# Rotary embedding of queries and keys: half-sum moved from GpSimd to VectorE for the odd half-projections

A Trainium2 kernel in raw Bass, reviewed for correctness before it was run.

## The reference

~~~python
import numpy as np
import jax
import jax.numpy as jnp
def _softmax(x, axis=-1):
    return jax.nn.softmax(x, axis=axis)
def _gelu(x):
    return jax.nn.gelu(x, approximate=True)
def _silu(x):
    return jax.nn.silu(x)
def _sigmoid(x):
    return jax.nn.sigmoid(x)
def _layernorm(x, axis=-1, eps=1e-05):
    m = jnp.mean(x, axis=axis, keepdims=True)
    v = jnp.var(x, axis=axis, keepdims=True)
    return (x - m) / jnp.sqrt(v + eps)
def _scatter_add(tgt, idx, src, axis=0):
    return tgt.at[idx].add(src)
def _segment_sum(src, seg, n):
    return jax.ops.segment_sum(src, seg, n)
kernel_name = 'mk_sandwich_d1_jaxref_r8_f1924f'
def setup_inputs(seed: int=0):
    np.random.seed(seed)
    _w = jnp.asarray
    def _L0_attn_setup():
        import jax, jax.numpy as jnp
        import numpy as np
        B, T, C = (2, 256, 128)
        N_HEAD = 16
        HEAD_DIM = C // N_HEAD
        ATTN_MODE = 'local'
        LOCAL_ATTN_CTX = 32
        def build_mask(n, attn_mode, local_attn_ctx):
            i = jnp.arange(n)[:, None]
            j = jnp.arange(n)[None, :]
            causal = j <= i
            if attn_mode == 'all':
                return causal
            if attn_mode == 'local':
                return causal & (j >= i - local_attn_ctx)
            if attn_mode == 'strided':
                return causal & (j % local_attn_ctx == 0)
            raise ValueError(attn_mode)
        key = jax.random.key(seed)
        k1, k2, k3 = jax.random.split(key, 3)
        s = 0.02
        return {'x': jax.random.normal(k1, (B, T, C), dtype=jnp.float32), 'W_attn': jax.random.normal(k2, (C, 3 * C), dtype=jnp.float32) * s, 'b_attn': jnp.zeros((3 * C,), dtype=jnp.float32), 'W_proj': jax.random.normal(k3, (C, C), dtype=jnp.float32) * s, 'b_proj': jnp.zeros((C,), dtype=jnp.float32)}
    _L0_attn_in = _L0_attn_setup()
    def _L0_ffn_setup():
        import jax, jax.numpy as jnp
        import numpy as np
        DIM = 128
        DEPTH = 6
        HEADS = 16
        DIM_HEAD = 64
        WINDOW = 32
        INNER = HEADS * DIM_HEAD
        DIM_INNER = int(DIM * 4 * 2 / 3)
        QK_SCALE = 8.0
        def shift_tokens(t):
            a, s = jnp.split(t, 2, -1)
            s = jnp.pad(s, ((0, 0), (1, 0), (0, 0)))[:, :-1]
            return jnp.concatenate([a, s], -1)
        def l2norm(t):
            return t / jnp.maximum(jnp.linalg.norm(t, axis=-1, keepdims=True), 1e-12)
        def rotate_half(x):
            x1, x2 = jnp.split(x, 2, -1)
            return jnp.concatenate([-x2, x1], -1)
        def rotary_tables(n):
            half = jnp.arange(0, DIM_HEAD, 2, dtype=jnp.float32)
            inv_freq = 1.0 / 10000.0 ** (half / DIM_HEAD)
            t = jnp.arange(n, dtype=jnp.float32)
            freqs = t[:, None] * inv_freq[None, :]
            freqs = jnp.concatenate([freqs, freqs], -1)
            base_scale = (half + 0.4 * DIM_HEAD) / (1.4 * DIM_HEAD)
            power = (t - n // 2) / (WINDOW // 2)
            scale = base_scale[None, :] ** power[:, None]
            scale = jnp.concatenate([scale, scale], -1)
            return (freqs, scale)
        def local_attention(q, k, v):
            b, h, n, d = q.shape
            w = WINDOW
            nw = n // w
            bq = q.reshape(b, h, nw, w, d)
            bk = k.reshape(b, h, nw, w, d)
            bv = v.reshape(b, h, nw, w, d)
            def look(t):
                p = jnp.pad(t, ((0, 0), (0, 0), (1, 0), (0, 0), (0, 0)))
                return jnp.concatenate([p[:, :, :nw], p[:, :, 1:]], axis=3)
            bk2, bv2 = (look(bk), look(bv))
            seq = jnp.arange(n).reshape(nw, w)
            seq_p = jnp.pad(seq, ((1, 0), (0, 0)), constant_values=-1)
            jt = jnp.concatenate([seq_p[:nw], seq_p[1:]], axis=1)
            it = seq[:, :, None]
            jb = jt[:, None, :]
            mask = (it < jb) | (it > jb + w) | (jb == -1)
            sim = jnp.einsum('bhwie,bhwje->bhwij', bq, bk2) * QK_SCALE
            sim = jnp.where(mask, -jnp.finfo(sim.dtype).max, sim)
            attn = jax.nn.softmax(sim, -1)
            out = jnp.einsum('bhwij,bhwje->bhwie', attn, bv2)
            return out.reshape(b, h, n, d)
        def attn_layer(x, Wqkv, qs, ksc, Wo):
            b, n, _ = x.shape
            qkv = x @ Wqkv
            q, k, v = jnp.split(qkv, 3, -1)
            sh = lambda t: t.reshape(b, n, HEADS, DIM_HEAD).transpose(0, 2, 1, 3)
            q, k, v = (sh(q), sh(k), sh(v))
            q = l2norm(q) * qs
            k = l2norm(k) * ksc
            freqs, scale = rotary_tables(n)
            cos, sin = (jnp.cos(freqs), jnp.sin(freqs))
            q = q * cos * scale + rotate_half(q) * sin * scale
            inv = 1.0 / scale
            k = k * cos * inv + rotate_half(k) * sin * inv
            out = local_attention(q, k, v)
            out = out.transpose(0, 2, 1, 3).reshape(b, n, INNER)
            return out @ Wo
        def ffn_layer(x, g, bln, W1, b1, W2, b2):
            mu = x.mean(-1, keepdims=True)
            var = ((x - mu) ** 2).mean(-1, keepdims=True)
            xn = (x - mu) / jnp.sqrt(var + 1e-05) * g + bln
            hg = xn @ W1 + b1
            a, gate = jnp.split(hg, 2, -1)
            return a * jax.nn.gelu(gate, approximate=False) @ W2 + b2
        key = jax.random.key(seed)
        ks = jax.random.split(key, 8)
        B, N = (2, 256)
        init = lambda k, shape: jax.random.normal(k, shape, jnp.float32) * 0.02
        return {'x': jax.random.normal(ks[0], (B, N, DIM), jnp.float32), 'Wqkv': init(ks[1], (DEPTH, DIM, 3 * INNER)), 'q_scale': jnp.ones((DEPTH, DIM_HEAD), jnp.float32), 'k_scale': jnp.ones((DEPTH, DIM_HEAD), jnp.float32), 'Wo': init(ks[2], (DEPTH, INNER, DIM)), 'ln_g': jnp.ones((DEPTH, DIM), jnp.float32), 'ln_b': jnp.zeros((DEPTH, DIM), jnp.float32), 'W1': init(ks[3], (DEPTH, DIM, 2 * DIM_INNER)), 'b1': jnp.zeros((DEPTH, 2 * DIM_INNER), jnp.float32), 'W2': init(ks[4], (DEPTH, DIM_INNER, DIM)), 'b2': jnp.zeros((DEPTH, DIM), jnp.float32)}
    _L0_ffn_in = _L0_ffn_setup()
    _d = {'L0_attn_x': _L0_attn_in['x'], 'L0_attn_W_attn': _L0_attn_in['W_attn'], 'L0_attn_b_attn': _L0_attn_in['b_attn'], 'L0_attn_W_proj': _L0_attn_in['W_proj'], 'L0_attn_b_proj': _L0_attn_in['b_proj'], 'L0_ffn_Wqkv': _L0_ffn_in['Wqkv'], 'L0_ffn_q_scale': _L0_ffn_in['q_scale'], 'L0_ffn_k_scale': _L0_ffn_in['k_scale'], 'L0_ffn_Wo': _L0_ffn_in['Wo'], 'L0_ffn_ln_g': _L0_ffn_in['ln_g'], 'L0_ffn_ln_b': _L0_ffn_in['ln_b'], 'L0_ffn_W1': _L0_ffn_in['W1'], 'L0_ffn_b1': _L0_ffn_in['b1'], 'L0_ffn_W2': _L0_ffn_in['W2'], 'L0_ffn_b2': _L0_ffn_in['b2']}
    _x0 = _d['L0_attn_x']
    _d['L0_attn_x'] = jax.random.normal(jax.random.fold_in(jax.random.key(seed), 1), (2, 1024, 128), dtype=_x0.dtype)
    del _x0
    return _d
def reference(L0_attn_x, L0_attn_W_attn, L0_attn_b_attn, L0_attn_W_proj, L0_attn_b_proj, L0_ffn_Wqkv, L0_ffn_q_scale, L0_ffn_k_scale, L0_ffn_Wo, L0_ffn_ln_g, L0_ffn_ln_b, L0_ffn_W1, L0_ffn_b1, L0_ffn_W2, L0_ffn_b2):
    def _L0_attn_ref(x, W_attn, b_attn, W_proj, b_proj):
        import jax, jax.numpy as jnp
        import numpy as np
        B, T, C = (2, 256, 128)
        N_HEAD = 16
        HEAD_DIM = C // N_HEAD
        ATTN_MODE = 'local'
        LOCAL_ATTN_CTX = 32
        def build_mask(n, attn_mode, local_attn_ctx):
            i = jnp.arange(n)[:, None]
            j = jnp.arange(n)[None, :]
            causal = j <= i
            if attn_mode == 'all':
                return causal
            if attn_mode == 'local':
                return causal & (j >= i - local_attn_ctx)
            if attn_mode == 'strided':
                return causal & (j % local_attn_ctx == 0)
            raise ValueError(attn_mode)
        b, t, c = x.shape
        qkv = x @ W_attn + b_attn
        q, k, v = jnp.split(qkv, 3, axis=-1)
        def heads(a):
            return a.reshape(b, t, N_HEAD, HEAD_DIM).transpose(0, 2, 1, 3)
        q, k, v = (heads(q), heads(k), heads(v))
        scale = 1.0 / np.sqrt(HEAD_DIM)
        scores = jnp.einsum('bhtd,bhsd->bhts', q, k) * scale
        mask = build_mask(t, ATTN_MODE, LOCAL_ATTN_CTX)
        scores = jnp.where(mask[None, None], scores, -jnp.inf)
        attn = jax.nn.softmax(scores, axis=-1)
        out = jnp.einsum('bhts,bhsd->bhtd', attn, v)
        out = out.transpose(0, 2, 1, 3).reshape(b, t, c)
        return out @ W_proj + b_proj
    def _L0_ffn_ref(x, Wqkv, q_scale, k_scale, Wo, ln_g, ln_b, W1, b1, W2, b2):
        import jax, jax.numpy as jnp
        import numpy as np
        DIM = 128
        DEPTH = 6
        HEADS = 16
        DIM_HEAD = 64
        WINDOW = 32
        INNER = HEADS * DIM_HEAD
        DIM_INNER = int(DIM * 4 * 2 / 3)
        QK_SCALE = 8.0
        def shift_tokens(t):
            a, s = jnp.split(t, 2, -1)
            s = jnp.pad(s, ((0, 0), (1, 0), (0, 0)))[:, :-1]
            return jnp.concatenate([a, s], -1)
        def l2norm(t):
            return t / jnp.maximum(jnp.linalg.norm(t, axis=-1, keepdims=True), 1e-12)
        def rotate_half(x):
            x1, x2 = jnp.split(x, 2, -1)
            return jnp.concatenate([-x2, x1], -1)
        def rotary_tables(n):
            half = jnp.arange(0, DIM_HEAD, 2, dtype=jnp.float32)
            inv_freq = 1.0 / 10000.0 ** (half / DIM_HEAD)
            t = jnp.arange(n, dtype=jnp.float32)
            freqs = t[:, None] * inv_freq[None, :]
            freqs = jnp.concatenate([freqs, freqs], -1)
            base_scale = (half + 0.4 * DIM_HEAD) / (1.4 * DIM_HEAD)
            power = (t - n // 2) / (WINDOW // 2)
            scale = base_scale[None, :] ** power[:, None]
            scale = jnp.concatenate([scale, scale], -1)
            return (freqs, scale)
        def local_attention(q, k, v):
            b, h, n, d = q.shape
            w = WINDOW
            nw = n // w
            bq = q.reshape(b, h, nw, w, d)
            bk = k.reshape(b, h, nw, w, d)
            bv = v.reshape(b, h, nw, w, d)
            def look(t):
                p = jnp.pad(t, ((0, 0), (0, 0), (1, 0), (0, 0), (0, 0)))
                return jnp.concatenate([p[:, :, :nw], p[:, :, 1:]], axis=3)
            bk2, bv2 = (look(bk), look(bv))
            seq = jnp.arange(n).reshape(nw, w)
            seq_p = jnp.pad(seq, ((1, 0), (0, 0)), constant_values=-1)
            jt = jnp.concatenate([seq_p[:nw], seq_p[1:]], axis=1)
            it = seq[:, :, None]
            jb = jt[:, None, :]
            mask = (it < jb) | (it > jb + w) | (jb == -1)
            sim = jnp.einsum('bhwie,bhwje->bhwij', bq, bk2) * QK_SCALE
            sim = jnp.where(mask, -jnp.finfo(sim.dtype).max, sim)
            attn = jax.nn.softmax(sim, -1)
            out = jnp.einsum('bhwij,bhwje->bhwie', attn, bv2)
            return out.reshape(b, h, n, d)
        def attn_layer(x, Wqkv, qs, ksc, Wo):
            b, n, _ = x.shape
            qkv = x @ Wqkv
            q, k, v = jnp.split(qkv, 3, -1)
            sh = lambda t: t.reshape(b, n, HEADS, DIM_HEAD).transpose(0, 2, 1, 3)
            q, k, v = (sh(q), sh(k), sh(v))
            q = l2norm(q) * qs
            k = l2norm(k) * ksc
            freqs, scale = rotary_tables(n)
            cos, sin = (jnp.cos(freqs), jnp.sin(freqs))
            q = q * cos * scale + rotate_half(q) * sin * scale
            inv = 1.0 / scale
            k = k * cos * inv + rotate_half(k) * sin * inv
            out = local_attention(q, k, v)
            out = out.transpose(0, 2, 1, 3).reshape(b, n, INNER)
            return out @ Wo
        def ffn_layer(x, g, bln, W1, b1, W2, b2):
            mu = x.mean(-1, keepdims=True)
            var = ((x - mu) ** 2).mean(-1, keepdims=True)
            xn = (x - mu) / jnp.sqrt(var + 1e-05) * g + bln
            hg = xn @ W1 + b1
            a, gate = jnp.split(hg, 2, -1)
            return a * jax.nn.gelu(gate, approximate=False) @ W2 + b2
        for i in range(DEPTH):
            x = attn_layer(shift_tokens(x), Wqkv[i], q_scale[i], k_scale[i], Wo[i]) + x
            x = ffn_layer(shift_tokens(x), ln_g[i], ln_b[i], W1[i], b1[i], W2[i], b2[i]) + x
        return x
    x = L0_attn_x
    x = x + _layernorm(_L0_attn_ref(_layernorm(x, axis=-1), L0_attn_W_attn, L0_attn_b_attn, L0_attn_W_proj, L0_attn_b_proj), axis=-1)
    x = x + _layernorm(_L0_ffn_ref(_layernorm(x, axis=-1), L0_ffn_Wqkv, L0_ffn_q_scale, L0_ffn_k_scale, L0_ffn_Wo, L0_ffn_ln_g, L0_ffn_ln_b, L0_ffn_W1, L0_ffn_b1, L0_ffn_W2, L0_ffn_b2), axis=-1)
    return x
_drawn_inputs = setup_inputs
def setup_inputs(seed=0):
    import zlib
    import numpy as np
    out = dict(_drawn_inputs(seed))
    spreads = {'L0_attn_b_attn': (0.0, 0.1),
     'L0_attn_b_proj': (0.0, 0.1),
     'L0_ffn_q_scale': (1.0, 0.6),
     'L0_ffn_k_scale': (1.0, 0.6),
     'L0_ffn_ln_g': (1.0, 0.6),
     'L0_ffn_ln_b': (0.0, 0.8),
     'L0_ffn_b1': (0.0, 0.8),
     'L0_ffn_b2': (0.0, 0.1)}
    factors = {'L0_ffn_W1': 4.384, 'L0_ffn_W2': 4.117}
    for name, (base, spread) in spreads.items():
        noise = np.random.default_rng([zlib.crc32(name.encode()), seed]).standard_normal(out[name].shape)
        drawn = base * np.exp(spread * noise) if base else spread * noise
        out[name] = jnp.asarray(drawn.astype(out[name].dtype))
    for name, factor in factors.items():
        out[name] = (out[name] * factor).astype(out[name].dtype)
    return out
~~~

## The kernel before

This version passed the check below.

Parts that the change does not touch are left out, as marked.

~~~python
import concourse.bass as bass
from concourse import mybir
from contextlib import ExitStack
B, N, C, P = 2, 1024, 128, 128
TILES = B * N // P
PER_SEQ = N // P
DEPTH, HEADS, WIN = 6, 16, 32
D = 64
DA = C // HEADS
INNER = HEADS * D
FF = int(C * 4 * 2 / 3)
KEYS = WIN + P
HALF = P // 2
SPAN = HALF + WIN
FF_CHUNKS = [(0, 128), (128, 128), (256, FF - 256)]
CHUNKS = HEADS // 2
ROWS = 32
PER_ROW = ROWS // DA
SUPER = 4
SUPERS = TILES // SUPER
HB = 8 * D
PAR = 9
EPS = 1e-5
QK_AT, V_AT = [0, 1, 2, 4], [3, 5]
COLUMN = [0, INNER, HB, 2 * INNER, INNER + HB, 2 * INNER + HB]
def build(nc, x, Wa, ba, Wp, bp, Wqkv, Wo, scales, W1, W2, par, rope, ident, identb, mask, select, out):
    f32, f32r, bf16 = mybir.dt.float32, mybir.dt.float32r, mybir.dt.bfloat16
    ALU, ACT, AX = mybir.AluOpType, mybir.ActivationFunctionType, mybir.AxisListType
    ctx = ExitStack()
    with ctx:
        def sb(name, shape, dt=f32):
            return ctx.enter_context(nc.sbuf_tensor(name, shape, dt))
        def sem(name):
            return ctx.enter_context(nc.semaphore(name))
        x_nat = sb("x_nat", [P, TILES, C])
        nat2 = sb("nat2", [P, 2, TILES, C])
        y_nat, ln_nat = nat2[:, 0], nat2[:, 1]
        xA = sb("xA", [C, TILES + 1, P + 1])
        xB = sb("xB", [C, TILES + 1, P + 1])
        w_hi = sb("w_hi", [C, 3 * INNER], f32r)
        w_lo = sb("w_lo", [C, 3 * INNER], f32r)
        wo = sb("wo", [P, CHUNKS, C])
        w1 = sb("w1", [C, 2 * FF])
        w2 = sb("w2", [P, 3, C])
        vec = sb("vec", [P, PAR])
        scl = sb("scl", [P, 4, D])
        rope0 = sb("rope0", [P, 4, PER_SEQ, D])
        ropeL = sb("ropeL", [P, 4, TILES, D])
        idf = sb("idf", [P, P])
        idb = sb("idb", [P, P], mybir.dt.uint16)
        sel = sb("sel", [P, PER_ROW])
        bias_c = sb("bias_c", [P, 3])
        bias_q = sb("bias_q", [P, 1])
        msk = sb("msk", [P, TILES, SPAN], mybir.dt.uint16)
        vspace = sb("vspace", [P, 4 * INNER])
        vw = vspace[0:SPAN, :].rearrange("p (r h c) -> p r h c", r=2, h=2)
        at = [0]
        def first_only(columns):
            at[0] += columns
            return vspace[:, at[0] - columns:at[0]]
        wa = first_only(3 * C)
        bias_p = first_only(C)
# ... lines 63 to 73 left out
        follows = sb("follows", [P, TILES])
        half_neg = sb("half_neg", [P, TILES])
        xs = sb("xs", [C, 2, P], f32r)
        xs_lo = sb("xs_lo", [C, 2, P], f32r)
        n2 = sb("n2", [P, 2, 8, 2])
        n2c = sb("n2c", [P, 2, 8])
        rn = sb("rn", [P, 2, 8])
        tc_ = sb("tc_", [P, 2, HB])
        ts_ = sb("ts_", [P, 2, HB])
        tsum = sb("tsum", [P, 2, HB])
        w_nat = sb("w_nat", [P, 2, HB])
        qT = sb("qT", [P, 2, 8, P])
# ... lines 86 to 95 left out
        xf = shared[:, used:used + 2 * SUPER * P].rearrange("p (a t q) -> p a t q", a=2, t=SUPER)
        used += 2 * SUPER * P
        xn = sb("xn", [P, SUPER, C])
        xnT = sb("xnT", [C, 2, SUPER * P])
        gl = shared[:, used:used + 2 * SUPER * P].rearrange("p (a q) -> p a q", a=2)
        hid = shared[:, 0:2 * 3 * SUPER * P].rearrange("p (a i q) -> p a i q", a=2, i=3)
        stats = sb("stats", [P, TILES, 6])
        mv = sb("mv", [P, TILES, 2])
        veps = sb("veps", [P, TILES])
        rstd = sb("rstd", [P, TILES])
        bank = [ctx.enter_context(nc.psum_tensor(f"bank{i}", [P, 512], f32)) for i in range(8)]
        PJ, SB, OB, YB = bank[0:2], bank[2:4], bank[5], bank[7]
        RING = {4: bank[4], 6: bank[6]}
        S1, QKV = (bank[2:4], bank[0:2]), bank[7]
        PROB1, PT1 = (prob[:, :, :], prob1), (pT[:, :, :], pT1)
        phase = sem("phase")
        x_in = [sem(f"x_in{s}") for s in range(SUPERS)]
        c_loaded = sem("c_loaded")
        scl_loaded, qkv_loaded, wo_loaded = sem("scl_loaded"), sem("qkv_loaded"), sem("wo_loaded")
        ffn_loaded = sem("ffn_loaded")
        edge = sem("edge")
        init_done = sem("init_done")
        rope_ready = sem("rope_ready")
        w_split, w_rest = sem("w_split"), sem("w_rest")
        n_eps, n_pow, n_norm, n_step = sem("n_eps"), sem("n_pow"), sem("n_norm"), sem("n_step")
        lnT_full, lnT_free = sem("lnT_full"), sem("lnT_free")
        a_bias, a_xs, a_pj = sem("a_bias"), sem("a_xs"), sem("a_pj")
        a_q, a_k, a_v, a_prev, a_keys = sem("a_q"), sem("a_k"), sem("a_v"), sem("a_prev"), sem("a_keys")
        a_s, a_max, a_p = sem("a_s"), sem("a_max"), sem("a_p")
        a_pt_full, a_pt_evac, a_pv = sem("a_pt_full"), sem("a_pt_evac"), sem("a_pv")
        a_seen, a_before = [sem("a_seen0"), sem("a_seen1")], [sem("a_before0"), sem("a_before1")]
        a_linv, a_o, a_ot_full, a_ot_evac = sem("a_linv"), sem("a_o"), sem("a_ot_full"), sem("a_ot_evac")
        a_wo, a_y = sem("a_wo"), sem("a_y")
        xs_ready, xs_rest = sem("xs_ready"), sem("xs_rest")
        pj_ready, pj_act, pj_dve = sem("pj_ready"), sem("pj_act"), sem("pj_dve")
        n2_ready, n2c_ready = sem("n2_ready"), sem("n2c_ready")
        pool_step, w_ready = sem("pool_step"), sem("w_ready")
        tp_full, tp_free, prev_ready = sem("tp_full"), sem("tp_free"), sem("prev_ready")
        s_ready, max_ready, p_ready = sem("s_ready"), sem("max_ready"), sem("p_ready")
        pt_full, pt_evac, pv_done = sem("pt_full"), sem("pt_evac"), sem("pv_done")
        v_seen = [sem("v_seen0"), sem("v_seen1")]
        v_prev = [sem("v_prev0"), sem("v_prev1")]
        linv_ready, o_evac = sem("linv_ready"), sem("o_evac")
        ot_full, ot_evac = sem("ot_full"), sem("ot_evac")
        wo_done, y_free = sem("wo_done"), sem("y_free")
        f_x, f_t1, f_st, f_eps, f_pow, f_xn, f_t2, f_xnT = (sem(n) for n in (
            "f_x", "f_t1", "f_st", "f_eps", "f_pow", "f_xn", "f_t2", "f_xnT"))
        f_gate, f_act, f_up, f_hid, f_down, f_out = (sem(n) for n in (
            "f_gate", "f_act", "f_up", "f_hid", "f_down", "f_out"))
        out_ready, out_stored = sem("out_ready"), sem("out_stored")
        CONSTS = 16 * 9
        def at_least(eng, s, value):
            if not (isinstance(value, int) and value <= 0):
                eng.wait_ge(s, value)
        def begin(eng, k):
            at_least(eng, phase, 4 * k)
        def end(eng):
            eng.drain().then_inc(phase, 1)
        T1, T2, GATE, UP, DOWN = bank[0:2], bank[6], (bank[2], bank[4]), (bank[3], bank[5]), bank[7]
        def tiles(eng, tile, close, base):
            tile(base, 0, 0, True, False)
            tile(base + 1, 1, 1, False, False)
            with eng.Fori(1, TILES // 2 - 1) as i:
                tile(base + i * 2, i * 2, 0, False, False)
                tile(base + i * 2 + 1, i * 2 + 1, 1, False, False)
            tile(base + TILES - 2, TILES - 2, 0, False, False)
            tile(base + TILES - 1, TILES - 1, 1, False, True)
            close(base + TILES - 1, TILES - 1, 1)
        def layers(eng, layer):
            layer(0, False)
            with eng.Fori(1, DEPTH - 1) as l:
                layer(l, False)
            layer(DEPTH - 1, True)
        def seen(t, p):
            return t * 16 + (32 if p == 0 else 16)
        def prev_in(t, p):
            return t * 8 + (0 if p == 0 else 8)
        block = ctx.enter_context(nc.Block())
        @block.sync
        def _(eng):
            for s in range(SUPERS):
                eng.dma_start(x_nat[:, s * SUPER:(s + 1) * SUPER, :],
                              x[s * SUPER * P:(s + 1) * SUPER * P, :].rearrange("(t p) c -> p t c", p=P)
                              ).then_inc(x_in[s], 16)
            for dst, src in ((idf[:, :], ident), (idb[:, :], identb), (wa, Wa), (wp, Wp),
                             (bias_c[:, :], ba), (bias_p, bp), (msk[:, :, :], mask),
                             (rope0[:, :, :, :], rope), (sel[:, :], select)):
                eng.dma_start(dst, src).then_inc(c_loaded, 16)
            def move_first(t, p, last=False):
                eng.wait_ge(a_v, t + 1)
# ... lines 186 to 229 left out
                    eng.wait_ge(wo_done, 2 * TILES * (l + 1))
                    eng.dma_start(wo[:, :, :], Wo[l + 1, :, :].rearrange("(i p) c -> p i c", p=P)).then_inc(wo_loaded, 16)
                    eng.wait_ge(f_out, SUPERS * (l + 1))
                    eng.dma_start(w1[:, :], W1[l + 1, :, :]).then_inc(ffn_loaded, 16)
                    eng.dma_start(w2[:, :, :], W2[l + 1, :, :].rearrange("(i p) c -> p i c", p=P)).then_inc(ffn_loaded, 16)
                    eng.dma_start(vec[:, :], par[l + 1, :, :]).then_inc(ffn_loaded, 16)
            for s in range(SUPERS):
                eng.wait_ge(out_ready, s + 1)
                eng.dma_start(out[s * SUPER * P:(s + 1) * SUPER * P, :].rearrange("(t p) c -> p t c", p=P),
                              x_nat[:, s * SUPER:(s + 1) * SUPER, :]).then_inc(out_stored, 16)
            eng.wait_ge(out_stored, 16 * SUPERS)
        @block.gpsimd
        def _(eng):
            def pow_norm(k, g):
                eng.wait_ge(n_eps, k * SUPERS + g + 1)
                nc.gpsimd.tensor_tensor(rstd[:, g * SUPER:(g + 1) * SUPER], veps[:, g * SUPER:(g + 1) * SUPER],
                                        half_neg[:, 0:SUPER], ALU.pow).then_inc(n_pow, 1)
            nc.gpsimd.memset(half_neg[:, :], -0.5).then_inc(init_done, 1)
            nc.gpsimd.memset(follows[:, :], 1.0).then_inc(init_done, 1)
            nc.gpsimd.memset(vw1[0:WIN, 0, 0, :], 0.0).then_inc(init_done, 1)
            nc.gpsimd.memset(xA[:, :, :], 0.0).then_inc(init_done, 1)
            eng.wait_ge(init_done, 4)
            nc.gpsimd.memset(follows[:, 0:TILES:PER_SEQ], 0.0).then_inc(init_done, 1)
            pow_norm(0, 0)
            pow_norm(0, 1)
            nc.gpsimd.memset(kT[:, :, :, :], 0.0).then_inc(init_done, 1)
            pow_norm(0, 2)
            pow_norm(0, 3)
            nc.gpsimd.memset(xB[:, :, :], 0.0).then_inc(init_done, 1)
            nc.gpsimd.memset(w_nat[:, :, :], 0.0).then_inc(init_done, 1)
            nc.gpsimd.memset(n2[:, :, :, :], 1e-24).then_inc(init_done, 1)
            eng.wait_ge(init_done, 9)
            def rotate(q_idx):
                for j in range(4):
                    r, Q = j % 2, q_idx + j
                    eng.wait_ge(n2c_ready, Q + 1)
                    nc.gpsimd.tensor_tensor(rn[:, r, :], n2c[:, r, :], half_neg[:, 0:8], ALU.pow).then_inc(pool_step, 1)
                    eng.wait_ge(pj_dve, Q + 1)
                    nc.gpsimd.tensor_tensor(tsum[:, r, :], tc_[:, r, :], ts_[:, r, :], ALU.add).then_inc(pool_step, 1)
                    eng.wait_ge(pool_step, Q * 2 + 2)
                    at_least(eng, tp_full, Q - 1)
                    nc.gpsimd.tensor_tensor(
                        w_nat[:, r, :].rearrange("p (h d) -> p h d", d=D), tsum[:, r, :].rearrange("p (h d) -> p h d", d=D),
                        rn[:, r, :].rearrange("p (h o) -> p h o", o=1).to_broadcast([P, 8, D]), ALU.mult).then_inc(w_ready, 1)
            end(eng)
            begin(eng, 1)
            def split_keys(t, p):
                if isinstance(t, int) and t == 0:
                    eng.wait_ge(c_loaded, CONSTS)
                eng.wait_ge(a_k, t + 1)
                eng.wait_ge(a_prev, t + 1)
                at_least(eng, a_s, t * 2 - 2)
                nc.gpsimd.tensor_tensor(
                    kEach[:, p, :, :], kT[:, p, 0, :].rearrange("p (o k) -> p o k", o=1).to_broadcast([P, PER_ROW, KEYS]),
                    sel[:, :].rearrange("p (h o) -> p h o", o=1).to_broadcast([P, PER_ROW, KEYS]),
                    ALU.mult).then_inc(a_keys, 1)
            def tables(l):
                for k in range(4):
                    table(l, k)
            def table(l, k):
                eng.wait_ge(scl_loaded, (l + 1) * 16)
                nc.gpsimd.tensor_tensor(
                    ropeL[:, k, :, :].rearrange("p (b t) d -> p b (t d)", b=B),
                    rope0[:, k, :, :].rearrange("p (o t) d -> p o (t d)", o=1).to_broadcast([P, B, PER_SEQ * D]),
                    scl[:, k, :].rearrange("p (o d) -> p o d", o=1).to_broadcast([P, TILES, D]),
                    ALU.mult).then_inc(rope_ready, 1)
            def rest(l, k, first=False):
                eng.wait_ge(w_split, l * 3 + k + 1)
                cols = slice(k * INNER, (k + 1) * INNER)
                nc.gpsimd.tensor_tensor(w_lo[:, cols], (wqkv0 if first else wqkv)[:, cols], w_hi[:, cols].bitcast(f32),
                                        ALU.subtract).then_inc(w_rest, 1)
            for t in range(TILES):
                split_keys(t, t % 2)
                if t in (3, 5, 7, 9):
                    table(0, (t - 3) // 2)
# ... lines 305 to 309 left out
            for k in (1, 2):
                for g in range(SUPERS):
                    pow_norm(k, g)
            nc.gpsimd.memset(vw[0:WIN, 0, 0, :], 0.0).then_inc(init_done, 1)
            eng.wait_ge(init_done, 10)
            end(eng)
            begin(eng, 3)
            rotate(0)
            def layer(l, last):
                with eng.Fori(1, TILES) as n:
                    rotate((n + l * TILES) * 4)
                for s in range(SUPERS):
                    F = l * SUPERS + s
                    eng.wait_ge(f_eps, F + 1)
                    nc.gpsimd.tensor_tensor(rstd[:, 0:SUPER], veps[:, 0:SUPER], half_neg[:, 0:SUPER], ALU.pow
                                            ).then_inc(f_pow, 1)
                    if not last and s in (1, 2):
# ... lines 327 to 337 left out
        def _(eng):
            def lnT(k):
                for s in range(SUPERS):
                    K = k * SUPERS + s
# ... lines 342 to 352 left out
            def copy_input(n, p):
                lo = C // 2
                nc.scalar.activation(xs[0:lo, p, :], xA[0:lo, n, 1:P + 1], ACT.Copy).then_inc(xs_ready, 1)
                nc.scalar.activation(xs[lo:C, p, :], xA[lo:C, n, 0:P], ACT.Copy).then_inc(xs_ready, 1)
            def split(l, k, first=False):
                eng.wait_ge(qkv_loaded, (l + 1) * 16)
                if not first:
                    eng.wait_ge(pj_ready, l * (6 * TILES))
                cols = slice(k * INNER, (k + 1) * INNER)
                nc.scalar.activation(w_hi[:, cols], (wqkv0 if first else wqkv)[:, cols], ACT.Copy).then_inc(w_split, 1)
            def shifted(l, s):
                lo, tl = C // 2, slice(s * SUPER, (s + 1) * SUPER)
                eng.wait_ge(y_free, l * TILES + (s + 1) * SUPER)
                if s >= 2:
                    eng.wait_ge(edge, l + 1)
                    eng.wait_ge(f_t1, l * SUPERS + s - 1)
                nc.scalar.activation(xf[0:lo, s % 2, :, :], xB[0:lo, tl, 1:P + 1], ACT.Copy).then_inc(f_x, 1)
                nc.scalar.activation(xf[lo:C, s % 2, :, :], xB[lo:C, tl, 0:P], ACT.Copy).then_inc(f_x, 1)
            def qkv_first(t, p):
                eng.wait_ge(a_pj, t + 1)
# ... lines 373 to 379 left out
                at_least(eng, a_seen[p], seen(t, p) - 32)
                at_least(eng, a_before[1 - p], t * 8 - (0 if p == 0 else 8))
                nc.scalar.activation(v_nat[:, p, 0:C], QKV[:, 2 * P:3 * P], ACT.Copy).then_inc(a_v, 1)
            def exps_first(t, p, G, b):
# ... lines 384 to 409 left out
            def square(t, j, fresh=False):
                eng.wait_ge(pj_ready, t * 6 + (QK_AT[j] + 1))
                if not (fresh and j < 2):
                    at_least(eng, n2_ready, t * 4 + (j - 1))
                nc.scalar.activation(sq[:, j % 2, :], PJ[QK_AT[j] % 2][:, :], ACT.Square).then_inc(pj_act, 1)
            def values(t, p, j):
                eng.wait_ge(pj_ready, t * 6 + (V_AT[j] + 1))
                at_least(eng, v_seen[p], seen(t, p) - 32)
                at_least(eng, v_prev[1 - p], t * 8 - (0 if p == 0 else 8))
                nc.scalar.activation(v_nat[:, p, j * HB:(j + 1) * HB], PJ[V_AT[j] % 2][:, :], ACT.Copy).then_inc(pj_act, 1)
            def heads_out_T(t, G, at):
# ... lines 421 to 423 left out
            def heads_T(t, p, j, at):
# ... lines 425 to 427 left out
                g0 = 4 * (j // 2)
                dst = qT[:, p, g0:g0 + 4, :] if j % 2 == 0 else kT[:, p, g0:g0 + 4, WIN:KEYS]
                nc.scalar.activation(dst, src, ACT.Copy).then_inc(tp_free, 1)
            eng.wait_ge(init_done, 9)
            lnT(0)
# ... lines 433 to 476 left out
            def layer(l, last):
                t0 = l * TILES
                def tile(t, n, p, opening, closing):
# ... lines 480 to 483 left out
                    if not closing:
                        square(t + 1, 0)
                    heads_T(t, p, 2, 6 if opening else 4)
                    if not opening:
                        heads_out_T(t - 1, 1, 6)
# ... lines 489 to 500 left out
                    if closing:
                        normed_T(0)
                    else:
                        values(t + 1, 1 - p, 0)
                        heads_T(t + 1, 1 - p, 0, 6)
                    probs_out(t, 1, 0, 4)
                    if closing:
                        normed_T(1)
                    else:
                        square(t + 1, 3)
                        values(t + 1, 1 - p, 1)
# ... lines 512 to 514 left out
                def normed_T(s):
                    F = l * SUPERS + s
# ... lines 517 to 568 left out
        def _(eng):
# ... lines 570 to 577 left out
            def deviations(g):
# ... lines 579 to 581 left out
                gl4 = slice(g * SUPER, (g + 1) * SUPER)
                nc.vector.tensor_scalar(veps[:, gl4], mv[:, gl4, 1], EPS, None, ALU.add).then_inc(n_eps, 1)
            def normalise(src, k, g):
                eng.wait_ge(n_pow, k * SUPERS + g + 1)
                for n in range(g * SUPER, (g + 1) * SUPER):
                    last = nc.vector.tensor_scalar(ln_nat[:, n, :], src[:, n, :], mv[:, n, 0:1], rstd[:, n:n + 1],
                                                   ALU.subtract, ALU.mult)
                return last
            steps = [0]
            def maxima_first(t, p, G):
                for b in range(2):
                    eng.wait_ge(a_s, t * 2 + (G + 1))
                    nc.vector.tensor_reduce(nmax[:, p, 8 * G + 4 * b:8 * G + 4 * b + 4],
                                            S1[G][b][:, 0:4 * SPAN].rearrange("p (h k) -> p h k", h=4),
                                            AX.X, ALU.max, negate=True).then_inc(a_max, 1)
            def probs_first(t, G, b):
                eng.wait_ge(a_pt_full, t * 4 + (2 * G + b + 1))
# ... lines 599 to 601 left out
            def heads_out_first(t, p):
# ... lines 603 to 606 left out
                nc.vector.tensor_tensor(
                    o_nat[:, 0, 0:C].rearrange("p (h d) -> p h d", d=DA), OB[:, 0:C].rearrange("p (h d) -> p h d", d=DA),
                    linv[:, p, :].rearrange("p (h o) -> p h o", o=1).to_broadcast([P, HEADS, DA]),
                    ALU.mult).then_inc(a_o, 1)
            def residual_first(t, n):
                eng.wait_ge(a_wo, t + 1)
                nc.vector.tensor_tensor(y_nat[:, n, :], RING[6][:, 0:C], bias_p, ALU.add).then_inc(a_y, 1)
            def copy_prev_first(t, n, p):
                at_least(eng, a_k, t)
                at_least(eng, a_keys, t - 1)
                nc.vector.tensor_scalar(kT[:, p, 0, 0:WIN], kT[:, 1 - p, 0, P:KEYS], follows[:, bass.ds(n, 1)], None,
                                        ALU.mult).then_inc(a_prev, 1)
            def maxima(t, p, G):
                for b in range(2):
                    eng.wait_ge(s_ready, t * 2 + (G + 1))
                    nc.vector.tensor_reduce(nmax[:, p, 8 * G + 4 * b:8 * G + 4 * b + 4],
                                            SB[b][:, 0:4 * SPAN].rearrange("p (h k) -> p h k", h=4),
                                            AX.X, ALU.max, negate=True).then_inc(max_ready, 1)
            def heads_out(t, p, G):
                eng.wait_ge(pv_done, t * 2 + (G + 1))
                hs = slice(8 * G, 8 * G + 8)
                nc.vector.reciprocal(linv[:, p, hs], lsum[:, p, hs]).then_inc(linv_ready, 1)
                eng.wait_ge(linv_ready, t * 2 + (G + 1))
                nc.vector.tensor_tensor(
                    o_nat[:, G, :].rearrange("p (h d) -> p h d", d=D), OB[:, :].rearrange("p (h d) -> p h d", d=D),
                    linv[:, p, hs].rearrange("p (h o) -> p h o", o=1).to_broadcast([P, 8, D]),
                    ALU.mult).then_inc(o_evac, 1)
            def residual(t, n):
                eng.wait_ge(wo_done, t * 2 + 2)
                nc.vector.tensor_tensor(xB[:, n + 1, 0:1], YB[:, P - 1:P], xA[:, n, P:P + 1], ALU.add)
                nc.vector.tensor_tensor(xB[:, n, 1:P + 1], YB[:, 0:P], xA[:, n, 1:P + 1], ALU.add
                                        ).then_inc(y_free, 1)
            def copy_prev(t, n, p):
                at_least(eng, tp_free, t * 4)
                at_least(eng, s_ready, t * 2 - 2)
                nc.vector.tensor_scalar(kT[:, p, :, 0:WIN], kT[:, 1 - p, :, P:KEYS], follows[:, bass.ds(n, 1)], None,
                                        ALU.mult).then_inc(prev_ready, 1)
            def input_rest(t, n, p):
                eng.wait_ge(xs_ready, t * 2 + 2)
                for a, rows in ((1, slice(0, C // 2)), (0, slice(C // 2, C))):
                    nc.vector.tensor_tensor(xs_lo[rows, p, :], xA[rows, n, a:P + a], xs[rows, p, :].bitcast(f32),
                                            ALU.subtract).then_inc(xs_rest, 1)
            def rotary(t, n, j, fresh=False):
                Q, r, pj = t * 4 + j, j % 2, PJ[QK_AT[j] % 2]
                eng.wait_ge(pj_act, t * 6 + (QK_AT[j] + 1))
                if not (fresh and j < 2):
                    at_least(eng, w_ready, Q - 1)
                heads3 = "p (h d) -> p h d"
                nc.vector.tensor_reduce(n2[:, r, :, 0], sq[:, r, :].rearrange(heads3, d=D), AX.X, ALU.add
                                        ).then_inc(n2_ready, 1)
                k = 2 * (j % 2)
                nc.vector.tensor_tensor(
                    tc_[:, r, :].rearrange(heads3, d=D), pj[:, :].rearrange(heads3, d=D),
                    ropeL[:, k, n, :].rearrange("p (o d) -> p o d", o=1).to_broadcast([P, 8, D]), ALU.mult)
                eng.wait_ge(n2_ready, Q + 1)
                nc.vector.tensor_reduce(n2c[:, r, :], n2[:, r, :, :], AX.X, ALU.max).then_inc(n2c_ready, 1)
                for a in range(2):
                    lo, hi = a * (D // 2), (1 - a) * (D // 2)
                    last = nc.vector.tensor_tensor(
                        ts_[:, r, :].rearrange(heads3, d=D)[:, :, lo:lo + D // 2],
                        pj[:, :].rearrange(heads3, d=D)[:, :, hi:hi + D // 2],
                        ropeL[:, k + 1, n, lo:lo + D // 2].rearrange("p (o d) -> p o d", o=1
                                                                     ).to_broadcast([P, 8, D // 2]), ALU.mult)
                last.then_inc(pj_dve, 1)
            for g in range(SUPERS):
                eng.wait_ge(x_in[g], 16)
                moments(x_nat, g)
                deviations(g)
                if g:
                    normalise(x_nat, 0, g - 1).then_inc(n_norm, 1)
            normalise(x_nat, 0, SUPERS - 1).then_inc(n_norm, 1)
            end(eng)
            begin(eng, 1)
            eng.wait_ge(c_loaded, CONSTS)
            nc.vector.tensor_scalar(bias_q[:, :], bias_c[:, 0:1], DA ** -0.5, None, ALU.mult).then_inc(a_bias, 1)
            copy_prev_first(0, 0, 0)
            copy_prev_first(1, 1, 1)
            maxima_first(0, 0, 0)
            maxima_first(0, 0, 1)
            def tile_first(t, n, p, opening, closing):
                ahead = not (isinstance(n, int) and n >= TILES - 2)
                probs_first(t, 0, 0)
                if not opening:
                    heads_out_first(t - 1, 1 - p)
                if ahead:
                    copy_prev_first(t + 2, n + 2, p)
                probs_first(t, 0, 1)
                if not closing:
                    maxima_first(t + 1, 1 - p, 0)
                if not opening:
                    residual_first(t - 1, n - 1)
                if not closing:
                    maxima_first(t + 1, 1 - p, 1)
                if not opening:
                    eng.wait_ge(a_y, t)
                    nc.vector.bn_stats(stats[:, n - 1, :], y_nat[:, n - 1, :])
                probs_first(t, 1, 0)
                probs_first(t, 1, 1)
            def close(t, n, p):
                heads_out_first(t, p)
# ... lines 707 to 711 left out
            def add_up(g):
                g4 = slice(g * SUPER, (g + 1) * SUPER)
                settle(normalise(y_nat, 1, g))
                settle(nc.vector.tensor_tensor(x_nat[:, g4, :], x_nat[:, g4, :], ln_nat[:, g4, :], ALU.add))
                moments(x_nat, g)
                deviations(g)
# ... lines 718 to 746 left out
            def layer(l, last):
                t0 = l * TILES
                def norm_stats(s):
                    F = l * SUPERS + s
# ... lines 751 to 757 left out
                    eng.wait_ge(f_st, F + 1)
                    nc.vector.tensor_scalar(veps[:, 0:SUPER], mv[:, 0:SUPER, 1], EPS, None, ALU.add).then_inc(f_eps, 1)
                def norm(s):
                    F = l * SUPERS + s
# ... lines 762 to 764 left out
                    for j in range(SUPER):
                        last = nc.vector.tensor_scalar(xn[:, j, :], T1[s % 2][:, j * C:(j + 1) * C], mv[:, j, 0:1],
                                                       rstd[:, j:j + 1], ALU.subtract, ALU.mult)
                    last.then_inc(f_xn, 1)
                def hidden(s, i):
# ... lines 770 to 773 left out
                    nc.vector.scalar_tensor_tensor(hid[0:m, s % 2, i, :], UP[r][0:m, :], vec[0:m, 2 + i:3 + i],
                                                   gl[0:m, r, :], ALU.add, ALU.mult).then_inc(f_hid, 1)
                def output(s):
                    eng.wait_ge(f_down, l * SUPERS + s + 1)
                    y4 = DOWN[:, :].rearrange("p (t q) -> p t q", t=SUPER)
                    t4 = slice(s * SUPER, (s + 1) * SUPER)
                    nc.vector.scalar_tensor_tensor(xA[:, s * SUPER + 1:(s + 1) * SUPER + 1, 0:1], y4[:, :, P - 1:P],
                                                   vec[:, 8:9], xB[:, t4, P:P + 1], ALU.add, ALU.add)
                    nc.vector.scalar_tensor_tensor(xA[:, t4, 1:P + 1], y4, vec[:, 8:9], xB[:, t4, 1:P + 1],
                                                   ALU.add, ALU.add).then_inc(f_out, 1)
                def tile(t, n, p, opening, closing):
                    maxima(t, p, 0)
# ... lines 786 to 791 left out
                    if closing:
                        norm(0)
                        norm_stats(1)
                    else:
                        rotary(t + 1, n + 1, 0)
                        rotary(t + 1, n + 1, 1)
                    maxima(t, p, 1)
                    if closing:
                        norm(1)
                    else:
                        rotary(t + 1, n + 1, 2)
                    heads_out(t, p, 0)
# ... lines 804 to 848 left out
            def final_sum(g):
                g4 = slice(g * SUPER, (g + 1) * SUPER)
                settle(normalise(y_nat, 3, g))
                nc.vector.tensor_tensor(x_nat[:, g4, :], x_nat[:, g4, :], ln_nat[:, g4, :], ALU.add).then_inc(out_ready, 1)
            final_moments(2)
            final_sum(0)
# ... lines 855 to 858 left out
        def _(eng):
# ... lines 860 to 870 left out
            def scores_first(t, n, p, G):
# ... lines 872 to 874 left out
                for b in range(2):
                    nc.tensor.matmul(S1[G][b][:, 0:4 * SPAN], idb[:, :].bitcast(bf16),
                                     msk[:, n, :].bitcast(bf16).rearrange("p (o k) -> p o k", o=1).to_broadcast([P, 4, SPAN]),
                                     start=True, stop=False, skip_group_check=True)
                for half in range(2):
# ... lines 880 to 918 left out
            def tile_first(t, n, p, opening, closing):
# ... lines 920 to 938 left out
                if opening:
                    eng.wait_ge(a_pt_evac, t * 4 + 1)
                else:
                    eng.wait_ge(a_ot_evac, t)
                transpose_probs_first(t, 1, 0)
                if opening:
                    eng.wait_ge(a_pt_evac, t * 4 + 2)
                else:
                    eng.wait_ge(a_y, t)
                transpose_probs_first(t, 1, 1)
# ... lines 949 to 954 left out
            def scores(t, n, p, G):
# ... lines 956 to 958 left out
                for b in range(2):
                    nc.tensor.matmul(SB[b][:, 0:4 * SPAN], idb[:, :].bitcast(bf16),
                                     msk[:, n, :].bitcast(bf16).rearrange("p (o k) -> p o k", o=1).to_broadcast([P, 4, SPAN]),
                                     start=True, stop=False, skip_group_check=True)
                for i in range(4):
# ... lines 964 to 990 left out
            def project(t, p, x, fresh=False):
                if x == 0:
                    eng.wait_ge(xs_rest, t * 2 + 2)
                if not (fresh and x < 2):
                    at_least(eng, pj_act, t * 6 + (x - 1))
                    if x in (0, 2, 3, 4):
                        at_least(eng, pj_dve, t * 4 + {0: 0, 2: 1, 3: 2, 4: 3}[x])
                hi, rest = w_hi[:, COLUMN[x]:COLUMN[x] + HB], w_lo[:, COLUMN[x]:COLUMN[x] + HB]
                nc.tensor.matmul(PJ[x % 2][:, :], xs[:, p, :], hi, start=True, stop=False)
                nc.tensor.matmul(PJ[x % 2][:, :], xs[:, p, :], rest, start=False, stop=False)
                nc.tensor.matmul(PJ[x % 2][:, :], xs_lo[:, p, :], hi, start=False, stop=True).then_inc(pj_ready, 1)
            def transpose_heads(t, j, at):
                eng.wait_ge(w_ready, t * 4 + (j + 1))
# ... lines 1004 to 1048 left out
            def layer(l, last):
                t0 = l * TILES
                def transpose_in(s):
                    F = l * SUPERS + s
# ... lines 1053 to 1074 left out
                def down(s):
                    F = l * SUPERS + s
                    eng.wait_ge(f_hid, F * 3 + 3)
                    if s:
                        eng.wait_ge(f_out, F)
                    else:
                        eng.wait_ge(y_free, t0 + TILES)
                    for i, (_, m) in enumerate(FF_CHUNKS):
                        last = nc.tensor.matmul(DOWN[:, :], w2[0:m, i, :], hid[0:m, s % 2, i, :], start=i == 0, stop=i == 2)
                    last.then_inc(f_down, 1)
                def tile(t, n, p, opening, closing):
# ... lines 1086 to 1088 left out
                    if closing:
                        eng.wait_ge(pj_act, t * 6 + 6)
                        eng.wait_ge(pj_dve, t * 4 + 4)
                        transpose_in(0)
                    else:
                        project(t + 1, 1 - p, 0)
                    if opening:
                        eng.wait_ge(tp_free, t * 4 + 1)
                    else:
                        eng.wait_ge(ot_evac, t * 2 - 1)
                    transpose_heads(t, 2, 6 if opening else 4)
                    if not opening:
                        eng.wait_ge(pt_evac, t * 4)
                        transpose_out(t - 1, 1, 6)
                        project_out(t - 1, 0)
                    if closing:
                        transpose_in(1)
                    else:
                        project(t + 1, 1 - p, 1)
                    eng.wait_ge(tp_free, t * 4 + (2 if opening else 3))
                    transpose_heads(t, 3, 4)
                    if opening:
# ... lines 1111 to 1206 left out
def kernel(L0_attn_x, L0_attn_W_attn, L0_attn_b_attn, L0_attn_W_proj, L0_attn_b_proj, L0_ffn_Wqkv, L0_ffn_q_scale,
# ... lines 1208 to 1211 left out
    A = np.ascontiguousarray
# ... lines 1213 to 1226 left out
    ins = {
# ... lines 1228 to 1231 left out
        "identity": eye, "identity_bf16": eyeb, "mask": mask, "select": np.tile(np.repeat(np.eye(PER_ROW, dtype=np.float32), DA, 0), (P // ROWS, 1)),
    }
    nc = bacc.Bacc("TRN2", target_bir_lowering=False, num_devices=1)
    aps = [nc.dram_tensor(k, a.shape, mybir.dt.from_np(a.dtype), kind="ExternalInput").ap() for k, a in ins.items()]
    out = nc.dram_tensor("out", (B * N, C), mybir.dt.float32, kind="ExternalOutput").ap()
# ... lines 1237 to 1240 left out
~~~

## The change

GpSimd did three steps for each half-projection of queries or keys: the inverse norm, the sum of the cosine and sine parts, and the scaling. For steps 1 and 3 the sum now runs on VectorE. VectorE takes the sine part into `ts_` first, then multiplies the projection by the cosine in place in its PSUM bank, and adds the two into `tsum`. GpSimd keeps the sum for steps 0 and 2, and its `pool_step` count stays at two per step so that its waits keep their form.

~~~diff
--- before.py
+++ after.py
@@ -20,8 +20,9 @@
 SUPERS = TILES // SUPER
 HB = 8 * D
 PAR = 9
 EPS = 1e-5
+SUMS = (1, 3)
 QK_AT, V_AT = [0, 1, 2, 4], [3, 5]
 COLUMN = [0, INNER, HB, 2 * INNER, INNER + HB, 2 * INNER + HB]
 def build(nc, x, Wa, ba, Wp, bp, Wqkv, Wo, scales, W1, W2, par, rope, ident, identb, mask, select, out):
     f32, f32r, bf16 = mybir.dt.float32, mybir.dt.float32r, mybir.dt.bfloat16
@@ -128,8 +129,9 @@
         a_wo, a_y = sem("a_wo"), sem("a_y")
         xs_ready, xs_rest = sem("xs_ready"), sem("xs_rest")
         pj_ready, pj_act, pj_dve = sem("pj_ready"), sem("pj_act"), sem("pj_dve")
         n2_ready, n2c_ready = sem("n2_ready"), sem("n2c_ready")
+        tc_done = sem("tc_done")
         pool_step, w_ready = sem("pool_step"), sem("w_ready")
         tp_full, tp_free, prev_ready = sem("tp_full"), sem("tp_free"), sem("prev_ready")
         s_ready, max_ready, p_ready = sem("s_ready"), sem("max_ready"), sem("p_ready")
         pt_full, pt_evac, pv_done = sem("pt_full"), sem("pt_evac"), sem("pv_done")
@@ -262,11 +264,13 @@
             def rotate(q_idx):
                 for j in range(4):
                     r, Q = j % 2, q_idx + j
                     eng.wait_ge(n2c_ready, Q + 1)
-                    nc.gpsimd.tensor_tensor(rn[:, r, :], n2c[:, r, :], half_neg[:, 0:8], ALU.pow).then_inc(pool_step, 1)
+                    nc.gpsimd.tensor_tensor(rn[:, r, :], n2c[:, r, :], half_neg[:, 0:8], ALU.pow
+                                            ).then_inc(pool_step, 2 if j in SUMS else 1)
                     eng.wait_ge(pj_dve, Q + 1)
-                    nc.gpsimd.tensor_tensor(tsum[:, r, :], tc_[:, r, :], ts_[:, r, :], ALU.add).then_inc(pool_step, 1)
+                    if j not in SUMS:
+                        nc.gpsimd.tensor_tensor(tsum[:, r, :], tc_[:, r, :], ts_[:, r, :], ALU.add).then_inc(pool_step, 1)
                     eng.wait_ge(pool_step, Q * 2 + 2)
                     at_least(eng, tp_full, Q - 1)
                     nc.gpsimd.tensor_tensor(
                         w_nat[:, r, :].rearrange("p (h d) -> p h d", d=D), tsum[:, r, :].rearrange("p (h d) -> p h d", d=D),
@@ -654,21 +658,34 @@
                 heads3 = "p (h d) -> p h d"
                 nc.vector.tensor_reduce(n2[:, r, :, 0], sq[:, r, :].rearrange(heads3, d=D), AX.X, ALU.add
                                         ).then_inc(n2_ready, 1)
                 k = 2 * (j % 2)
-                nc.vector.tensor_tensor(
-                    tc_[:, r, :].rearrange(heads3, d=D), pj[:, :].rearrange(heads3, d=D),
-                    ropeL[:, k, n, :].rearrange("p (o d) -> p o d", o=1).to_broadcast([P, 8, D]), ALU.mult)
-                eng.wait_ge(n2_ready, Q + 1)
-                nc.vector.tensor_reduce(n2c[:, r, :], n2[:, r, :, :], AX.X, ALU.max).then_inc(n2c_ready, 1)
-                for a in range(2):
-                    lo, hi = a * (D // 2), (1 - a) * (D // 2)
-                    last = nc.vector.tensor_tensor(
-                        ts_[:, r, :].rearrange(heads3, d=D)[:, :, lo:lo + D // 2],
-                        pj[:, :].rearrange(heads3, d=D)[:, :, hi:hi + D // 2],
-                        ropeL[:, k + 1, n, lo:lo + D // 2].rearrange("p (o d) -> p o d", o=1
-                                                                     ).to_broadcast([P, 8, D // 2]), ALU.mult)
-                last.then_inc(pj_dve, 1)
+                def by_cosine(dst):
+                    return nc.vector.tensor_tensor(
+                        dst.rearrange(heads3, d=D), pj[:, :].rearrange(heads3, d=D),
+                        ropeL[:, k, n, :].rearrange("p (o d) -> p o d", o=1).to_broadcast([P, 8, D]), ALU.mult)
+                def by_sine():
+                    for a in range(2):
+                        lo, hi = a * (D // 2), (1 - a) * (D // 2)
+                        last = nc.vector.tensor_tensor(
+                            ts_[:, r, :].rearrange(heads3, d=D)[:, :, lo:lo + D // 2],
+                            pj[:, :].rearrange(heads3, d=D)[:, :, hi:hi + D // 2],
+                            ropeL[:, k + 1, n, lo:lo + D // 2].rearrange("p (o d) -> p o d", o=1
+                                                                         ).to_broadcast([P, 8, D // 2]), ALU.mult)
+                    return last
+                def clamp():
+                    eng.wait_ge(n2_ready, Q + 1)
+                    nc.vector.tensor_reduce(n2c[:, r, :], n2[:, r, :, :], AX.X, ALU.max).then_inc(n2c_ready, 1)
+                if j in SUMS:
+                    by_sine()
+                    clamp()
+                    by_cosine(pj[:, :]).then_inc(tc_done, 1)
+                    eng.wait_ge(tc_done, t * len(SUMS) + (SUMS.index(j) + 1))
+                    nc.vector.tensor_tensor(tsum[:, r, :], pj[:, :], ts_[:, r, :], ALU.add).then_inc(pj_dve, 1)
+                else:
+                    by_cosine(tc_[:, r, :])
+                    clamp()
+                    by_sine().then_inc(pj_dve, 1)
             for g in range(SUPERS):
                 eng.wait_ge(x_in[g], 16)
                 moments(x_nat, g)
                 deviations(g)
~~~

## The check

The check is the build for the chip, then a run in the instruction-level simulator with its race detector on. The run must end, and the outputs must be finite and agree with the reference within bounds. The ways it can end:

A. it passes
B. a data race: two accesses to the same memory (SBUF, PSUM or DRAM) that nothing orders, a PSUM bank conflict among them
C. a semaphore race: a wait that different increments can meet, or an increment or clear that is not ordered with a wait and can change what the wait sees
D. deadlock or hang: instructions wait on each other for ever, whether the build finds the cycle, the simulator stops, or the run times out
E. NaN or inf turns up in an output or on the way
F. wrong values: finite, but they differ from the reference by more than the check allows
G. a read of memory that was never written or still holds another tile's data, or an access out of bounds
H. the build refuses the kernel: no space, an operand or instruction that the hardware rules do not allow, or a check of the builder such as low-precision accumulation
I. the chip stops the program with an error

## The review, before the run

**In-place product in PSUM (least trusted).** For j=1 the bank is PJ[1] (x=1). For j=3 it is PJ[0] (x=4). VectorE now writes a bank that it used only to read, so every other user of the bank must be ordered.
- ScalarE: `square` reads the bank and increments `pj_act`. VectorE first waits `pj_act >= t*6 + QK_AT[j] + 1`, which is 6t+2 or 6t+5. Those counts are exactly the squares of x=1 and x=4, because ScalarE works in x order.
- TensorE, after x=1: the next write to PJ[1] is x=3, which waits `pj_dve >= 4t+2`.
- TensorE, after x=4: the next write to PJ[0] is x=0 of the next tile, which waits `pj_dve >= 4(t+1)`. The closing tile waits `t * 4 + 4` before it reuses the banks as T1.
- `pj_dve` is now raised by the final add, the last reader of the bank, so these waits still cover it.
- The next group opens with `start=True`, so VectorE's write cannot leak into an accumulation.

**Order inside VectorE.**
- `by_sine()` reads `pj` before `by_cosine(pj[:, :])` overwrites it. This is a same-engine write after read with no semaphore between. The engine runs in order and `clamp` stands between them. The Trainium skill's VectorE page reports stale data for read-after-write only.
- The add reads `pj` after the product wrote it. This read-after-write is closed by `tc_done`.
- The same wait covers `ts_`, since the sine products are issued before the product that increments. The old code relied on the same rule: `tc_` had no increment of its own and was covered by `pj_dve`.
- `by_cosine` has identical input and output patterns, so it is a plain elementwise in-place operation.

**`tc_done` counts.** There are two increments per tile. The waits are 2t+1 for j=1 and 2t+2 for j=3, with t absolute over layers, like `pj_act` and `w_ready`. Tile 0 waits for 1 and 2. No trip is skipped or doubled.

**`tsum[:, 1]`.** The writer is now VectorE and the reader is GpSimd's multiply. The read waits `pj_dve >= Q+1`, raised by the writing add. Rewriting at Q needs the multiply of Q-2 finished, and `at_least(eng, w_ready, Q - 1)` says so. The `fresh` exemption for j<2 concerns only the first tile of each layer. `tsum[:, 0]` remains GpSimd's and is disjoint.

**`ts_[:, 1]`.** VectorE reads it at Q-2 and writes it at Q. The same `w_ready` wait implies that the Q-2 add completed. `tc_[:, 1]` is now neither written nor read.

**`pool_step`.** Even steps give 1+1 and odd steps give 2, so the total after step Q is 2Q+2, which is what the wait asks. The odd pow alone reaches it, so `rn` is complete before the multiply. The peak is 768.
- The doubtful point is `then_inc(pool_step, 2 ...)` on a compute instruction. Every other visible compute increment is 1, and the Trainium skill's overview says that compute semaphores increment by 1. `then_inc` takes a value argument, so 2 is probably accepted, but no visible line proves it.

**Hardware rules.** Each VectorE product and the add has one PSUM input (`pj`) and one SBUF input (`ropeL` or `ts_`). The PSUM output is fp32. All operands start at partition 0. About 90 semaphores are in use.

**Deadlock.** The only new wait is VectorE on its own earlier increment. GpSimd waits on VectorE exactly as before, with fewer instructions.

**Numerics.** The result is the same fp32 products and the same sum, computed on another engine. The clamp still precedes the pow through `n2c_ready`.

Two residual risks remain: the increment by 2 being refused at build, and the race detector objecting to the unsynchronised write after read on `pj`.

Chances: A 71%, B 10%, C 3%, D 2%, E 1%, F 2%, G 1%, H 9%, I 1%.

Forecast: A

## The result

The version failed with a data race.

~~~text
RaceCondition: Single-core race (core 0)
WRITE(bank1) without proper synchronization with prior op READ(bank1) which is DVE instruction #364, but this WRITE is only synchronized with DVE instructions through #363.
Prior Instruction I-4084 : DVE TensorTensor out=[dt.float32@ts__set+512:[[1024, 128], [64, 8], [1, 32]]] in=[dt.float32@bank1_set+32:[[512, 128], [64, 8], [1, 32]], dt.float32@ropeL_set+3072:[[4096, 128], [0, 8], [1, 32]]] op=AluOpType.mult 
Current Instruction I-4088 : DVE TensorTensor out=[dt.float32@bank1_set:[[512, 128], [1, 512]]] in=[dt.float32@bank1_set:[[512, 128], [1, 512]], dt.float32@ropeL_set+2048:[[4096, 128], [0, 8], [1, 64]]] op=AluOpType.mult  update:S[tc_done]++1
~~~

## The repair

A later version passed the same check. Against the failing version:

~~~diff
--- before.py
+++ after.py
@@ -124,19 +124,19 @@
         a_q, a_k, a_v, a_prev, a_keys = sem("a_q"), sem("a_k"), sem("a_v"), sem("a_prev"), sem("a_keys")
         a_s, a_max, a_p = sem("a_s"), sem("a_max"), sem("a_p")
         a_pt_full, a_pt_evac, a_pv = sem("a_pt_full"), sem("a_pt_evac"), sem("a_pv")
         a_seen, a_before = [sem("a_seen0"), sem("a_seen1")], [sem("a_before0"), sem("a_before1")]
         a_linv, a_o, a_ot_full, a_ot_evac = sem("a_linv"), sem("a_o"), sem("a_ot_full"), sem("a_ot_evac")
         a_wo, a_y = sem("a_wo"), sem("a_y")
         xs_ready, xs_rest = sem("xs_ready"), sem("xs_rest")
         pj_ready, pj_act, pj_dve = sem("pj_ready"), sem("pj_act"), sem("pj_dve")
         n2_ready, n2c_ready = sem("n2_ready"), sem("n2c_ready")
-        tc_done = sem("tc_done")
+        ts_done, tc_done = sem("ts_done"), sem("tc_done")
         pool_step, w_ready = sem("pool_step"), sem("w_ready")
         tp_full, tp_free, prev_ready = sem("tp_full"), sem("tp_free"), sem("prev_ready")
         s_ready, max_ready, p_ready = sem("s_ready"), sem("max_ready"), sem("p_ready")
         pt_full, pt_evac, pv_done = sem("pt_full"), sem("pt_evac"), sem("pv_done")
         v_seen = [sem("v_seen0"), sem("v_seen1")]
         v_prev = [sem("v_prev0"), sem("v_prev1")]
         linv_ready, o_evac = sem("linv_ready"), sem("o_evac")
         ot_full, ot_evac = sem("ot_full"), sem("ot_evac")
         wo_done, y_free = sem("wo_done"), sem("y_free")
@@ -670,20 +670,21 @@
                             ts_[:, r, :].rearrange(heads3, d=D)[:, :, lo:lo + D // 2],
                             pj[:, :].rearrange(heads3, d=D)[:, :, hi:hi + D // 2],
                             ropeL[:, k + 1, n, lo:lo + D // 2].rearrange("p (o d) -> p o d", o=1
                                                                          ).to_broadcast([P, 8, D // 2]), ALU.mult)
                     return last
                 def clamp():
                     eng.wait_ge(n2_ready, Q + 1)
                     nc.vector.tensor_reduce(n2c[:, r, :], n2[:, r, :, :], AX.X, ALU.max).then_inc(n2c_ready, 1)
                 if j in SUMS:
-                    by_sine()
+                    by_sine().then_inc(ts_done, 1)
                     clamp()
+                    eng.wait_ge(ts_done, t * len(SUMS) + (SUMS.index(j) + 1))
                     by_cosine(pj[:, :]).then_inc(tc_done, 1)
                     eng.wait_ge(tc_done, t * len(SUMS) + (SUMS.index(j) + 1))
                     nc.vector.tensor_tensor(tsum[:, r, :], pj[:, :], ts_[:, r, :], ALU.add).then_inc(pj_dve, 1)
                 else:
                     by_cosine(tc_[:, r, :])
                     clamp()
                     by_sine().then_inc(pj_dve, 1)
             for g in range(SUPERS):
                 eng.wait_ge(x_in[g], 16)
~~~

## Which parts matter

Each of these was run through the same check:

- only the part of the repair at lines 133 to 133 (from `tc_done = sem("tc_done")`) of the failing version: failed with a data race, as before

## Why

**The fault.** In the `if j in SUMS:` branch, `by_sine()` reads `pj` in two products. Then `by_cosine(pj[:, :])` overwrites all 512 columns of the same bank. All are VectorE instructions, and the first wait that covers the sine products is the one on `tc_done`, after the overwrite.

**The message, matched to the code.**
- Bank 1 is `PJ[QK_AT[1] % 2]`, so this is j=1, with k = 2 and k+1 = 3.
- The prior read takes `ropeL_set+3072`. That is 3 × 16 tiles × 64, so n = 0 and `lo` = 0. Its bank offset is 32, which is `hi` for a=0. It is the first of the two sine products.
- The current write takes `ropeL_set+2048` = 2 × 16 × 64, with output `bank1_set`, 512 columns, and `update:S[tc_done]++1`. It is the cosine product.

The read covers columns 32–63 of each head and the write covers them all, so they overlap.

**What VectorE had waited for.** The order in the code is:
1. the `n2` reduce, which increments `n2_ready`;
2. sine, a=0;
3. sine, a=1;
4. `eng.wait_ge(n2_ready, Q + 1)`;
5. the clamp, which increments `n2c_ready`;
6. the cosine product.

The wait in step 4 proves that step 1 is done and says nothing of steps 2 and 3. If the reduce is #363, the a=0 product is #364, which agrees with "only synchronized with DVE instructions through #363". The clamp adds nothing, because there is no wait on `n2c_ready` between it and the cosine product. The tool did not accept program order on VectorE as ordering this write after the read.

Before the change the cosine product wrote `tc_`, and VectorE never wrote the bank in `rotary`. Steps 0 and 2 still work that way. Step 3 has the same shape on bank 0. The tool printed only one conflict, but nothing in the code orders step 3 either.

**The repair.** `by_sine().then_inc(ts_done, 1)` marks the a=1 product. `eng.wait_ge(ts_done, t * len(SUMS) + (SUMS.index(j) + 1))` then holds the cosine product until that mark arrives. The a=0 read, which is earlier on the same engine, is covered too, since the tool counts "through" an instruction number. There are two increments per tile and the waits are 2t+1 and 2t+2, so the counts meet exactly.

This establishes a real order and is not a way of hiding the conflict from the check. The declaration of `ts_done` is needed only so that the other two lines have a semaphore. Alone it changed nothing: that run failed with a data race as before. The increment and the wait were not run separately, but neither orders anything without the other.

A repair without a new semaphore might be `eng.wait_ge(n2c_ready, Q + 1)` between `clamp()` and the cosine product, since the clamp follows both sine products. Not run.

**Not settled.** The message does not name the layer. Of the position, the offsets fix the tile alone, n = 0. The increment of 2 on `pool_step` did no harm under this check, because the repaired version keeps it and passes.

## On a chip

Not shown either way. The Trainium skill's VectorE page measures stale data for a same-engine read after write without a semaphore, but reports no measurement of a write after a read between two instructions. Here a second sine product and the clamp stand between the reported read and the write, so the harm may be the checker's objection alone.

## The review in hindsight

The review named the exact pair and still chose A: "This is a same-engine write after read with no semaphore between. The engine runs in order and `clamp` stands between them. The Trainium skill's VectorE page reports stale data for read-after-write only." It gave most weight to the race detector accepting program order for a write after a read, though it listed the detector's objection among its residual risks. A page that measures one hazard was given too much weight for another hazard, and for the check.

"`clamp` stands between them" orders nothing under this check. The clamp's wait is `eng.wait_ge(n2_ready, Q + 1)`, which is met by the reduce before the sine products, and its own increment goes to `n2c_ready`, which VectorE does not wait on before the cosine product.

The code also hinted that hazards other than read after write get a semaphore on one engine. GpSimd has `eng.wait_ge(init_done, 4)` before it rewrites part of `follows`, which it had itself just filled. That is a write after a write, though the same wait also covers the read of `half_neg` in the `pow_norm` calls that follow.

The cross-engine orders and the `pool_step` arithmetic held. The 9% for the build was misplaced: the increment of 2 was accepted.

## What to carry to other kernels

When a result is moved in place over an operand, list every earlier reader of that buffer on the same engine as well as on the others. For each such reader, look for a semaphore wait, or on the same engine an explicit drain, before the overwrite that covers it. An instruction in between did not by itself order the two under this check, so find which instruction's completion the latest wait really covers, and whether the last read is among those covered.
